# A change to a kernel

A Trainium2 kernel in raw Bass. Each change is traced through the code before it is run; then its result is given, and at the end why.

## The inputs

The reference program's inputs, by name, type and shape:

~~~text
x: float32 [4, 1024, 256]
ctx_1024: float32 [4, 154, 256]
mask_BxSxS2_if1: int32 [4, 1024, 154]
L0_attn_Wd_q_w: float32 [256, 128]
L0_attn_Wd_q_b: float32 [128]
L0_attn_Wu_q_w: float32 [128, 256]
L0_attn_Wu_q_b: float32 [256]
L0_attn_Wq_r_w: float32 [128, 256]
L0_attn_Wq_r_b: float32 [256]
L0_attn_Wk_r_w: float32 [256, 256]
L0_attn_Wk_r_b: float32 [256]
L0_attn_Wd_kv_w: float32 [256, 128]
L0_attn_Wd_kv_b: float32 [128]
L0_attn_Wu_k_w: float32 [128, 256]
L0_attn_Wu_k_b: float32 [256]
L0_attn_Wu_v_w: float32 [128, 256]
L0_attn_Wu_v_b: float32 [256]
L0_attn_Wo_w: float32 [256, 256]
L0_attn_Wo_b: float32 [256]
L0_xattn_W0: float32 [256, 256]
L0_xattn_b0: float32 [256]
L0_xattn_W1: float32 [256, 256]
L0_xattn_b1: float32 [256]
L0_xattn_W2: float32 [256, 256]
L0_xattn_b2: float32 [256]
L0_xattn_W3: float32 [256, 256]
L0_xattn_b3: float32 [256]
L0_ffn_choice_w: float32 [8, 256]
L0_ffn_w1: float32 [8, 256, 512]
L0_ffn_w2: float32 [8, 512, 256]
~~~

## The kernel

This version passes the check below. Parts that the changes do not touch are left out, as marked.

~~~python
from contextlib import ExitStack
import numpy as np
import concourse.bass as bass
from concourse import mybir
F32 = mybir.dt.float32
BF16 = mybir.dt.bfloat16
I32 = mybir.dt.int32
U32 = mybir.dt.uint32
ALU = mybir.AluOpType
ACT = mybir.ActivationFunctionType
AX = mybir.AxisListType
P = 128
B, S, D = 4, 1024, 256
H = 16
HD = D // H
SK = 154
SKR = SK - P
T = S // P
C = D // P
N = 512
HALVES = S // N
LAT = 128
E, F = 8, 512
CAP = S * 2 // E
EPS = 1e-5
TERMS = [(0, 0), (0, 1), (0, 2), (1, 0), (1, 1), (2, 0)]
KQ = HD * len(TERMS)
KM = KQ + 3
MASKED = -float(2 ** 120)
SCALE_SELF = float(1.0 / np.sqrt(np.float32(H + LAT + LAT)))
SCALE_CROSS = float(1.0 / np.sqrt(np.float32(HD)))
G = 2
TILES = G * HALVES
NG = H // G
V32 = 32
TURN_IN = [("xT", "D")] * 4
LATENTS = [("ctq", "D")] * 2 + [("ctkv", "D")] * 2
TURN_CTX = [("ctxT", "D")]
VALUES = [("v", "D")] * 4 + [("kx", "D"), ("vx", "D"), ("vxr", "D")]
FRONT = TURN_IN + LATENTS + TURN_CTX + [("q", "D")] * 8 + [("k", "D")] * 8 + VALUES
MID = ([("o", "D")] * T + [("oT", "DA"[n % 2]) for n in range(4)] + [("y", "D")] * 4
       + [("x1T", "DA"[n % 2]) for n in range(4)] + [("qx", "D")] * 4)
OX = [("ox", "D")] * T
OXT = [("oxT", "DA"[n % 2]) for n in range(4)]
YX = [("yx", "D")] * 4
X2T = [("x2T", "DA"[n % 2]) for n in range(4)]
LOGIT = [("logit", "D")]
BACK = OX + OXT + YX + X2T + LOGIT
WOVEN = ([("q", "D")] * 4 + OX + [("q", "D")] * 4 + TURN_CTX + OXT + [("k", "D")] * 4 + YX + [("k", "D")] * 4
         + X2T + LOGIT + VALUES)
class Plan:
    def __init__(self, *stages):
        self.items = sum(stages, [])
        self.start = sum(([sum(map(len, stages[:n]))] * len(stage) for n, stage in enumerate(stages)), [])
    def nth(self, name, n=0):
        return [i for i, (item, _) in enumerate(self.items) if item == name][n]
    def taken(self, engine, upto):
        return sum(e == engine for _, e in self.items[:upto])
FIRST, EACH, LAST = Plan(FRONT), Plan(MID + TURN_IN + LATENTS, WOVEN), Plan(MID, BACK)
class Place:
    def __init__(self, plan, b=0):
        self.plan, self.b, self.nth, self.waited = plan, b, plan.nth, {}
    def made(self, upto):
        before = 0 if self.plan is FIRST else self.b * len(EACH.items) + len(FRONT)
        return before + (upto + START)
    def taken(self, engine, upto):
        ahead = 10 ** 6
        before = (0 if self.plan is FIRST
                  else self.b * EACH.taken(engine, ahead) + FIRST.taken(engine, ahead))
        return before + (self.plan.taken(engine, upto) + START)
    def bank(self, idx):
        return (idx - self.plan.start[idx]) % 8
# ... lines 73 to 76 left out
PIECES = 13
RING = 4
PIECES_OF = [len(range(i, PIECES, RING)) for i in range(RING)]
SM_SELF, SM_CROSS = H * T * HALVES, H * 3
ST_SELF, ST_CROSS = NG * HALVES * T * G, NG * (TILES + 1)
LAG = 2
# ... lines 83 to 99 left out
    banks, before, free = [], [], [3, 4]
# ... lines 101 to 110 left out
TURN_SELF, TURN_CROSS = 3, 4
START = 2
COPIED = 16
BITS = 30
COLS = 5
UNITS = 2 * B
ORDER_SELF = schedule(SM_SELF // NG, ST_SELF // NG, 12, TURN_SELF)
ORDER_CROSS = schedule(SM_CROSS // NG, ST_CROSS // NG, 18, TURN_CROSS)
BANKS_SELF, BEFORE_SELF = score_banks(ORDER_SELF)
BANKS_CROSS, BEFORE_CROSS = score_banks(ORDER_CROSS)
SM_ALL, ST_ALL = SM_SELF + SM_CROSS, ST_SELF + ST_CROSS
def decoder_block(nc, a, out):
    ctx = ExitStack()
    with ctx:
        def sb(name, shape, dt=F32):
            return ctx.enter_context(nc.sbuf_tensor(name, shape, dt))
        def sem(name):
            return ctx.enter_context(nc.semaphore(name))
        def dram(name, shape, dt):
            return nc.dram_tensor(name, shape, dt, kind="Internal").ap()
        PS = ctx.enter_context(nc.psum_tensor("banks", [P, 8, N], F32))
# ... lines 132 to 157 left out
        brow = sb("brow", [P, 4, D])
# ... lines 159 to 162 left out
        xT = sb("xT", [P, C, S])
# ... lines 164 to 175 left out
        V = sb("V", [P, T, H, V32])
# ... lines 177 to 184 left out
        xb = sb("xb", [P, T, D])
# ... lines 186 to 218 left out
        BE = B * E
# ... lines 220 to 258 left out
        late = early.rearrange("p (b t d) -> p b t d", b=2, d=D)
        fin = [z, xb, late[:, 0], late[:, 1]]
        fmv = sb("fmv", [P, B, T, 2])
        frstd = sb("frstd", [P, B, T])
        fshift = sb("fshift", [P, B, T])
        s_wa = sem("latent_weights_loaded")
        s_wb = sem("front_weights_loaded")
        s_w = sem("weights_loaded")
        s_ms = sem("memory_set")
        s_mi = sem("mask_loaded")
        s_on = sem("ones_loaded")
        s_x = sem("x_loaded")
        s_id = sem("identities_ready")
        s_pool = sem("pool_chain")
        s_dve = sem("dve_chain")
        s_act = sem("act_chain")
        s_item = sem("product_ready")
        s_evd = sem("product_taken_by_dve")
        s_eva = sem("product_taken_by_act")
        s_mask = sem("mask_ready")
        s_xb = sem("residual_ready")
        s_p1 = sem("part1_ready")
        s_p2 = sem("rest_ready")
# ... lines 282 to 303 left out
        ROWS_P = lambda ap: ap.rearrange("(t p) d -> p t d", p=P)
        def wait(eng, semaphore, value):
            eng.wait_ge(semaphore, value)
        def wait_apart(eng, *waits):
            values = [v if isinstance(v, int) else eng.to_reg(v) for v in waits[1::2]]
            eng.wait_ge(s_id, 1)
            for semaphore, value in zip(waits[0::2], values):
                eng.wait_ge(semaphore, value)
        from_one = [s_xb, s_item, s_mask, s_p2, s_evd, s_eva, s_x2, s_nt, s_ne, s_gt, s_y, s_si, s_te, s_ye,
                    s_pk, s_pe2] + s_pw + s_nl
        @blk.sync
        def _(sp):
            for semaphore in from_one:
                sp.sem_inc(semaphore, START)
            def load_x(b):
                if not isinstance(b, int):
                    wait_apart(sp, s_pu, (b - 1) * ST_ALL + ST_SELF)
                sp.dma_start(x[:, :, :], ROWS_P(a["x"][bass.ds(b * S, S), :])).then_inc(s_x, 16)
                sp.dma_start(cx[:, 0, :], a["ctx"][bass.ds(b * SK, P), :]).then_inc(s_x, 16)
                sp.dma_start(cx[0:SKR, 1, :], a["ctx"][bass.ds(b * SK + P, SKR), :]).then_inc(s_x, 16)
            def load_mask(b):
                sp.dma_start(mask_i[:, :, :], a["mask"][bass.ds(b * S, S), :].rearrange("(t p) d -> p t d", p=P)
                             ).then_inc(s_mi, 16)
            chunks = lambda name: a[name].rearrange("(c p) n -> p c n", p=P)
            load_x(0)
            for semaphore, loads in (
                (s_wa, [(bcol[:, :], a["bias_columns"]), (wdq[:, :, :], chunks("Wd_q")),
                        (wdkv[:, :, :], chunks("Wd_kv"))]),
                (s_wb, [(wqr[:, :], a["Wq_r"]), (wuq[:, :], a["Wu_q"]), (cosT[:, :], a["cos"]),
                        (sinT[:, :], a["sin"]), (wkr[:, :, :], chunks("Wk_r")), (wuk[:, :], a["Wu_k"]),
                        (wuv[:, :], a["Wu_v"]), (w1x[:, :, :], chunks("W1T")), (w2x[:, :, :], chunks("W2T")),
                        (brow[:, :, :], a["bias_rows"].rearrange("a r d -> a (r d)").to_broadcast([P, 4 * D])
                         .rearrange("p (r d) -> p r d", r=4))]),
                (s_w, [(wo[:, :, :], chunks("Wo")), (w0[:, :, :], chunks("W0T")), (w3[:, :, :], chunks("W3T")),
                       (wch[:, :, :], chunks("choiceT"))]),
            ):
                for dst, src in loads:
                    sp.dma_start(dst, src).then_inc(semaphore, 16)
            load_mask(0)
            def store_piece(b, i, dst, cols):
                sp.wait_ge(s_p4, b * PIECES + i + 1)
                for k in range(3):
                    sp.dma_start(dst[k], part[:, i % RING, k, 0:cols]).then_inc(s_pw[i % RING], 16)
            def stored(b, i):
                wait_apart(sp, *[w for r in range(RING) for w in (
                    s_pw[r], 48 * (b * PIECES_OF[r] + len(range(r, i + 1, RING))) + START)])
            def rows_of(parts, c, half):
                rows = parts.rearrange("k (h c d) n -> k c h d n", c=C, d=HD // C)
                return [rows[k, c, :, :, half * N:(half + 1) * N] for k in range(3)]
            def load_stack(dst, parts, mc, which, s):
                for t, term in enumerate(TERMS):
                    src = parts[term[which], mc * P:(mc + 1) * P, :].rearrange("(h d) n -> d h n", d=HD)
                    sp.dma_start(dst[t * HD:(t + 1) * HD, mc * 8:(mc + 1) * 8, :], src).then_inc(s, 16)
            def load_minus_max(b, n, g):
# ... lines 358 to 361 left out
            def store_front(b, pieces):
                for i in pieces:
                    store_piece(b, i, rows_of(q_parts if i < 4 else k_parts, i % 2, i % 4 // 2), N)
            def load_q(b):
                stored(b, 3)
                load_stack(qst, q_parts, 0, 0, s_ql[0])
            def store_keys(b):
                store_front(b, (6, 7))
                stored(b, 7)
                wait_apart(sp, s_xb, b * 2 + 1 + START)
                load_stack(kst, k_parts, 0, 1, s_kl[0])
                load_stack(kst, k_parts, 1, 1, s_kl[1])
                sp.dma_start(kst[KQ:KM, :, :].rearrange("p h (a n) -> p (h a) n", n=P),
                             onesb[0:KM - KQ, :].rearrange("p (a n) -> p a n", a=1).to_broadcast(
                                 [KM - KQ, H * T, P])).then_inc(s_on, 16)
                load_stack(qst, q_parts, 1, 0, s_ql[1])
                store_piece(b, 8, [kx_parts[:, k, :, :].rearrange("p c n -> p (c n)") for k in range(3)], C * SK)
                stored(b, 8)
                for c in range(C):
                    for t, term in enumerate(TERMS):
                        src = kx_parts[:, term[1], c, :].rearrange("(h d) n -> d h n", d=HD)
                        sp.dma_start(kxst[t * HD:(t + 1) * HD, c * 8:(c + 1) * 8, 0:SK], src).then_inc(s_kx, 16)
            def batch(b, more):
                for g in range(NG):
                    load_minus_max(b, g, g)
                if more:
                    load_x(b + 1)
                wait_apart(sp, s_ql[0], b * 192 + 96, s_ql[1], b * 192 + 96)
                for i in range(9, 13):
                    mc, half = (i - 9) // 2, (i - 9) % 2
                    store_piece(b, i, [q_parts[k, mc * P:(mc + 1) * P, half * N:(half + 1) * N]
                                       for k in range(3)], N)
                    if i % 2 == 0:
                        stored(b, i)
                        load_stack(qst, q_parts, mc, 0, s_ql[mc])
                for g in range(NG):
                    load_minus_max(b, NG + g, g)
                if more:
                    at = Place(EACH, b)
                    wait_apart(sp, s_item, at.made(at.nth("ox", T - 1) + 1))
                    load_mask(b + 1)
                    wait_apart(sp, s_ql[0], b * 192 + 192, s_ql[1], b * 192 + 192, s_kl[0], b * 96 + 96,
                               s_kl[1], b * 96 + 96, s_kx, b * 192 + 192)
                    store_front(b + 1, range(6))
                    load_q(b + 1)
                    store_keys(b + 1)
                wait_apart(sp, s_ln, (b * 2 + 2) * T)
                sp.dma_start(ROWS_P(x2_rows[bass.ds(b * S, S), :]), z[:, :, :]).then_inc(s_x2, 16)
            store_front(0, range(6))
            load_q(0)
            store_keys(0)
            with sp.Fori(0, B - 1) as b:
                batch(b, True)
            batch(B - 1, False)
            sp.wait_ge(s_pu, B * ST_ALL)
            def load_expert(e, i):
                sp.dma_start(we1[i], a["w1"][bass.ds(e, 1), :, :].rearrange("a (c p) f -> p (a c) f", p=P)
                             ).then_inc(s_we[i], 16)
                sp.dma_start(we2[i], a["w2"][bass.ds(e, 1), :, :].rearrange("a (c p) d -> p (a c) d", p=P)
                             ).then_inc(s_we[i], 16)
            load_expert(0, 0)
# ... lines 423 to 427 left out
            for b in range(B):
                sp.wait_ge(s_sc[b], E * 32 + COPIED)
                sp.dma_start(fin[b][:, :, :], ROWS_P(acc_rows[b * S:(b + 1) * S, :])).then_inc(s_al[b], 16)
            for b in range(B):
                sp.wait_ge(s_fl, b + 1)
                sp.dma_start(ROWS_P(out[b * S:(b + 1) * S, :]), fin[b][:, :, :]).then_inc(s_out, 16)
            sp.wait_ge(s_out, B * 16)
            sp.wait_ge(s_x2, B * 16 + START)
        @blk.gpsimd
        def _(pool):
# ... lines 438 to 463 left out
            pool.memset(maskb[:, :, SK:160], MASKED).then_inc(s_ms, 1)
            def split(b, i, cols):
                p, r = i % 2, i % RING
                pool.wait_ge(s_p1, b * PIECES + i + 1)
                pool.tensor_tensor(rest[:, p, 0:cols], full[:, p, 0:cols], part[:, r, 0, 0:cols],
                                   ALU.subtract).then_inc(s_p2, 1)
                pool.wait_ge(s_p3, b * PIECES + i + 1)
                pool.tensor_tensor(part[:, r, 2, 0:cols], rest[:, p, 0:cols], part[:, r, 1, 0:cols],
                                   ALU.subtract).then_inc(s_p4, 1)
            def rsqrt(b, n):
                pool.wait_ge(s_z, b * 2 + n + 1)
                pool.tensor_tensor(rstd[:, :], ve[:, :], mhalf[:, :], ALU.pow).then_inc(s_rs, 1)
            def residual(b, at):
                wait_apart(pool, s_x, b * 48 + 48)
                if at is not None:
                    wait_apart(pool, s_evd, at.taken("D", at.nth("yx", 3) + 1))
                pool.tensor_tensor(xb[:, :, :], x[:, :, :], brow[:, 1:2, :].to_broadcast([P, T, D]),
                                   ALU.add).then_inc(s_xb, 1)
            def mask_bias(b):
                wait_apart(pool, s_mi, b * 16 + 16)
                pool.tensor_scalar(maskb[:, :, 0:SK], mask_i[:, :, :], 0.0, MASKED, ALU.is_equal,
                                   ALU.mult).then_inc(s_mask, 1)
            def batch(b, more):
                rsqrt(b, 0)
                pool.wait_ge(s_ln, b * 2 * T + T)
                pool.tensor_tensor(xb[:, :, :], z[:, :, :], brow[:, 3:4, :].to_broadcast([P, T, D]),
                                   ALU.add).then_inc(s_xb, 1)
                for i in range(9, 13):
                    split(b, i, N)
                if more:
                    for i in range(6):
                        split(b + 1, i, N)
                rsqrt(b, 1)
                if more:
                    residual(b + 1, Place(EACH, b))
                    for i in (6, 7):
                        split(b + 1, i, N)
                    split(b + 1, 8, C * SK)
                    mask_bias(b + 1)
            pool.wait_ge(s_wb, 160)
            residual(0, None)
            for i in range(9):
                split(0, i, C * SK if i == 8 else N)
            mask_bias(0)
            with pool.Fori(0, B - 1) as b:
                batch(b, True)
            batch(B - 1, False)
            pool.wait_ge(s_x2, B * 16 + START)
            for b in range(B):
                rows = slice(b * S, (b + 1) * S)
                pool.dma_start(acc_rows[rows, :], x2_rows[rows, :]).then_inc(s_sc[b], COPIED)
            for b in range(B):
                pool.wait_ge(s_sc[b], COPIED)
            def gather(b, half):
                for j in range(2):
                    pool.indirect_dma_start(xg[b][:, j, :], None, x2_rows,
                                            bass.IndirectOffsetOnAxis(tok_g[half][:, b, j:j + 1], 0)
                                            ).then_inc(s_g[b], 16)
            def scatter(b, half):
                for j in range(2):
                    pool.indirect_dma_start(acc_rows, bass.IndirectOffsetOnAxis(tok_s[half][:, b, j:j + 1], 0),
                                            yg[b][:, j, :], None, compute_op=ALU.add).then_inc(s_sc[b], 16)
            def experts(i, last):
                for u in range(UNITS):
                    half, b = divmod(u, B)
                    more = not (last and half == 1)
                    if b == 0:
                        wait_apart(pool, s_tk, i * 4 + half * 2 + (3 if more else 2))
# ... lines 532 to 546 left out
        def _(act):
            def taken_before(at, idx):
                act.wait_ge(s_item, at.made(idx + 1))
            def copy_item(at, idx, dst, cols=N):
                taken_before(at, idx)
                act.activation(dst, PS[:, at.bank(idx), 0:cols], ACT.Copy).then_inc(s_eva, 1)
            def part1(at, b, i, cols):
                p, r = i % 2, i % RING
                act.wait_ge(s_evd, at.taken("D", at.piece(i) + 1))
                act.wait_ge(s_pw[r], 48 * (b * PIECES_OF[r] + (i // RING)) + START)
                act.activation(part[:, r, 0, 0:cols], full[:, p, 0:cols], ACT.Copy).then_inc(s_p1, 1)
# ... lines 558 to 561 left out
            def attention(b, n0, units, scale):
                per = units // NG
                banks = BANKS_CROSS if n0 else BANKS_SELF
                for n in range(units + LAG + 1):
                    if n < units:
                        act.wait_ge(s_st, b * ST_ALL + n0 + n + 1)
                        if n0 + n >= 4:
                            act.wait_ge(s_pu, b * ST_ALL + n0 + n - 3)
                        act.activation(pT[:, n % 4, :], PS[:, banks[n], :], ACT.Exp,
                                       scale=scale).then_inc(s_ex, 1)
                    m = n - LAG - 1
                    if m >= 0 and m % per == per - 1:
                        k = m // per
                        act.wait_ge(s_pu, b * ST_ALL + n0 + m + 1)
                        if n0 == 0 and k == 0:
                            act.wait_ge(s_mask, b + 1 + START)
                        act.activation(oT[:, k, :], PS[:, 5 + k % 2, :],
                                       ACT.Copy).then_inc(s_ave, 1)
            def parts(at, b, i0, i1):
                for i in range(i0, i1 + 1):
                    if i < i1:
                        part1(at, b, i, C * SK if i == 8 else N)
                    if i > i0:
                        part2(b, i - 1, C * SK if i == 9 else N)
            def turned_half(at, name):
                for n in (1, 3):
                    copy_item(at, at.nth(name, n), xT[:, n // 2, (n % 2) * N:(n % 2 + 1) * N])
            def batch(b, more):
                at = Place(EACH if more else LAST, b)
                attention(b, 0, ST_SELF, SCALE_SELF)
                turned_half(at, "oT")
                turned_half(at, "x1T")
                parts(at, b, 9, 13)
                attention(b, ST_SELF, ST_CROSS, SCALE_CROSS)
                if more:
                    parts(at, b + 1, 0, 2)
                turned_half(at, "oxT")
                if more:
                    parts(at, b + 1, 2, 8)
                turned_half(at, "x2T")
                act.wait_ge(s_evd, at.taken("D", at.nth("logit") + 1))
                act.activation(lge[:, :, :], lg[:, :, :], ACT.Exp).then_inc(s_le, 1)
                if more:
                    parts(at, b + 1, 8, 9)
            parts(Place(FIRST), 0, 0, 9)
            with act.Fori(0, B - 1) as b:
                batch(b, True)
            batch(B - 1, False)
            with act.Fori(0, E // 2) as i:
                for u in range(UNITS):
                    k = u % 2
                    act.wait_ge(s_y, i * UNITS + u - 1 + START)
                    for fh in range(2):
# ... lines 615 to 623 left out
        FRONT_STEPS = 4
        DVE_STEPS = FRONT_STEPS + NG * (4 + 3) + 2 * (T + 2) + 4
        @blk.vector
        def _(dve):
# ... lines 628 to 632 left out
            def ready(at, idx):
                dve.wait_ge(s_item, at.made(idx + 1))
            def copy_item(at, idx, dst, cols=N):
                ready(at, idx)
                dve.tensor_copy(dst, PS[:, at.bank(idx), 0:cols]).then_inc(s_evd, 1)
            def full_free(b, i):
                dve.wait_ge(s_p2, b * PIECES + max(0, i - 1) + START)
            def roped(at, b, i):
                half, name, c0 = i % 4 // 2, "qk"[i // 4], (2, 6)[i // 4]
                idx = at.nth(name, 4 * half)
                cols = slice(half * N, (half + 1) * N)
                dve.wait_ge(s_evd, at.taken("D", idx))
                for c in range(C):
                    ready(at, idx + c)
                    dve.scalar_tensor_tensor(out=by_cos[:, c, :], in0=PS[:, at.bank(idx + c), :],
                                             scalar=bcol[:, c0 + 2 + c:c0 + 3 + c], in1=cosT[:, cols],
                                             op0=ALU.add, op1=ALU.mult)
                    dve.scalar_tensor_tensor(out=by_sin[:, c, :], in0=PS[:, at.bank(idx + c), :],
                                             scalar=bcol[:, c0 + 2 + c:c0 + 3 + c], in1=sinT[:, cols],
                                             op0=ALU.add, op1=ALU.mult).then_inc(s_evd, 1)
                dve.wait_ge(s_evd, at.taken("D", idx + 2))
                dve.tensor_tensor(by_cos[:, 0, :], by_cos[:, 0, :], by_sin[:, 1, :], ALU.subtract)
                link(dve.tensor_tensor(by_cos[:, 1, :], by_cos[:, 1, :], by_sin[:, 0, :], ALU.add))
                for c in range(C):
                    full_free(b, i + c)
                    ready(at, idx + 2 + c)
                    dve.scalar_tensor_tensor(out=full[:, c, :], in0=PS[:, at.bank(idx + 2 + c), :],
                                             scalar=bcol[:, c0 + c:c0 + c + 1], in1=by_cos[:, c, :],
                                             op0=ALU.add, op1=ALU.add).then_inc(s_evd, 1)
            def attention(b, n0, g0, order, cross):
                sm_group = (SM_CROSS if cross else SM_SELF) // NG
                for what, n in order:
                    if what == "smax":
                        dve.wait_ge(s_sm, b * SM_ALL + n0 + n + 1)
                        g, k = divmod(n, sm_group)
                        if cross:
                            j, t0, nt = k // 3, 3 * (k % 3), min(3, T - 3 * (k % 3))
                            dve.tensor_reduce(nmf[:, t0:t0 + nt, j:j + 1],
                                              PS[:, n % 3, 0:nt * SK].rearrange("p (t k) -> p t k", k=SK),
                                              AX.X, ALU.max, negate=True).then_inc(s_smu, 1)
                        else:
                            j, t, half = k // (T * HALVES), k // HALVES % T, k % HALVES
                            dve.tensor_reduce(mh[:, 0, t, j, half:half + 1], PS[:, n % 3, :],
                                              AX.X, ALU.max).then_inc(s_smu, 1)
                        if k == sm_group - 1:
                            p = (g0 + g) % 2
                            dve.wait_ge(s_smu, b * SM_ALL + n0 + n + 1)
                            if not cross:
                                link(dve.tensor_reduce(nmf[:, :, :], mh[:, 0, :, :, :], AX.X, ALU.max,
                                                          negate=True))
                            dve.wait_ge(s_nt, b * 2 * NG + max(0, g0 + g - 1) + START)
                            link(dve.tensor_copy(nmp[:, p, :, 0:G], nmf[:, :, :]))
                            link(dve.tensor_tensor(nmr[:, :, :], nmf[:, :, :], nmp[:, p, :, 0:G],
                                                      ALU.subtract))
                            link(dve.tensor_copy(nmp[:, p, :, G:2 * G], nmr[:, :, :]))
                            dve.tensor_tensor(nmp[:, p, :, 2 * G:3 * G], nmr[:, :, :], nmp[:, p, :, G:2 * G],
                                              ALU.subtract).then_inc(s_nm, 1)
                    elif what == "turn":
                        dve.wait_ge(s_nt, b * 2 * NG + g0 + n + 1 + START)
                        m = g0 + n
                        dve.wait_ge(s_nl[m % 2], 48 * (b * NG + m // 2) + START)
                        dve.tensor_copy(nmT[:, m % 2, :], PS[0:3 * G, 7, :].bitcast(BF16)).then_inc(s_ne, 1)
            def heads_out(at, b, name, n0, n1):
                if n0 == 0:
                    if name == "ox":
                        dve.wait_ge(s_xb, b * 2 + 2 + START)
                    else:
                        dve.wait_ge(s_x2, b * 16 + START)
                for n in range(n0, n1):
                    idx, (chunk, c) = at.nth(name, n), divmod(n, 4)
                    ready(at, idx)
                    heads = PS[:, at.bank(idx), :].rearrange("p (h a k) -> p a h k", a=HALVES, k=V32)
                    sums = rz[:, n % 2, :].rearrange("p (a h) -> p a h", a=HALVES)
                    link(dve.reciprocal(sums, heads[:, :, :, HD]))
                    for a in range(HALVES):
                        ins = dve.tensor_tensor(
                            z[:, a * 4 + c, chunk * P:(chunk + 1) * P].rearrange("p (h k) -> p h k", k=HD),
                            heads[:, a, :, 0:HD],
                            sums[:, a, :].rearrange("p (h k) -> p h k", k=1).to_broadcast([P, H // 2, HD]), ALU.mult)
                    ins.then_inc(s_evd, 1)
            def residual_sum(at, name):
                for k in range(4):
                    idx = at.nth(name, k)
                    ready(at, idx)
                    dve.tensor_tensor(z[:, 2 * k:2 * k + 2, :],
                                      PS[:, at.bank(idx), :].rearrange("p (t d) -> p t d", t=2),
                                      xb[:, 2 * k:2 * k + 2, :], ALU.add).then_inc(s_evd, 1)
                    dve.wait_ge(s_evd, at.taken("D", idx + 1))
                    for t in (2 * k, 2 * k + 1):
                        ins = dve.bn_stats(st6[:, t, :], z[:, t, :])
# ... lines 723 to 725 left out
                link(ins)
                dve.tensor_scalar(ve[:, :], mv[:, :, 1], EPS, None, ALU.add).then_inc(s_z, 1)
            def normalise(b, n):
                dve.wait_ge(s_rs, b * 2 + n + 1)
                for t in range(T):
                    dve.tensor_scalar(z[:, t, :], z[:, t, :], mv[:, t, 0:1], rstd[:, t:t + 1],
                                      ALU.subtract, ALU.mult).then_inc(s_ln, 1)
            def turn_in(at):
                for n in range(4):
                    copy_item(at, at.nth("xT", n), xTf[:, n // 2, (n % 2) * N:(n % 2 + 1) * N])
            def latents(at):
                for name, dst, col in (("ctq", ctq, 0), ("ctkv", ctkv, 1)):
                    for half in range(HALVES):
                        idx = at.nth(name, half)
                        ready(at, idx)
                        dve.tensor_scalar(dst[:, half * N:(half + 1) * N], PS[:, at.bank(idx), :],
                                          bcol[:, col:col + 1], None, ALU.add).then_inc(s_evd, 1)
            def turned_half(at, name):
                for n in (0, 2):
                    copy_item(at, at.nth(name, n), xT[:, n // 2, (n % 2) * N:(n % 2 + 1) * N])
            def turn_ctx(at):
                copy_item(at, at.nth("ctxT"), cxT[:, :, :].rearrange("p c n -> p (c n)"), C * SK)
            def values(at, b):
                for k in range(4):
                    idx = at.nth("v", k)
                    ready(at, idx)
                    for t in range(2):
                        ins = dve.tensor_tensor(
                            V[:, 2 * k + t, :, 0:HD],
                            PS[:, at.bank(idx), t * D:(t + 1) * D].rearrange("p (h d) -> p h d", d=HD),
                            brow[:, 0, :].rearrange("p (h d) -> p h d", d=HD), ALU.add)
                    ins.then_inc(s_evd, 1)
                idx = at.nth("kx")
                ready(at, idx)
                full_free(b, 8)
                for c in range(C):
                    ins = dve.tensor_scalar(full[:, 0, c * SK:(c + 1) * SK],
                                            PS[:, at.bank(idx), c * SK:(c + 1) * SK],
                                            bcol[:, 10 + c:11 + c], None, ALU.add)
                ins.then_inc(s_evd, 1)
                idx = at.nth("vx")
                ready(at, idx)
                dve.tensor_tensor(Vx[:, :, 0:HD], PS[:, at.bank(idx), 0:D].rearrange("p (h d) -> p h d", d=HD),
                                  brow[:, 2, :].rearrange("p (h d) -> p h d", d=HD), ALU.add).then_inc(s_evd, 1)
                idx = at.nth("vxr")
                ready(at, idx)
                for j in range(TILES):
                    rows = slice(V32 * j, V32 * j + SKR)
                    ins = dve.tensor_tensor(
                        Vr[rows, :, 0:HD],
                        PS[rows, at.bank(idx), 0:D].rearrange("p (g j d) -> p g j d", j=G, d=HD)[:, :, j // HALVES, :],
                        brow[rows, 2, :].rearrange("p (g j d) -> p g j d", j=G, d=HD)[:, :, j // HALVES, :], ALU.add)
                ins.then_inc(s_evd, 1)
            def softmax_experts(at, b):
                idx = at.nth("logit")
                ready(at, idx)
                lgp = PS[:, at.bank(idx), 0:T * E].rearrange("p (t e) -> p t e", e=E)
                link(dve.tensor_reduce(lgm[:, :], lgp, AX.X, ALU.max))
                dve.tensor_tensor(lg[:, :, :], lgp,
                                  lgm[:, :].rearrange("p (t e) -> p t e", e=1).to_broadcast([P, T, E]),
                                  ALU.subtract).then_inc(s_evd, 1)
                dve.wait_ge(s_le, b + 1)
                link(dve.tensor_reduce(lgs[:, :], lge[:, :, :], AX.X, ALU.add))
                link(dve.reciprocal(lgm[:, :], lgs[:, :]))
                link(dve.tensor_tensor(prob[:, :, bass.ds(b * E, E)], lge[:, :, :],
                                       lgm[:, :].rearrange("p (t e) -> p t e", e=1).to_broadcast([P, T, E]),
                                       ALU.mult))
            def batch(b, more):
                at = Place(EACH if more else LAST, b)
                chain["before"], chain["steps"] = b * DVE_STEPS + FRONT_STEPS, 0
                attention(b, 0, 0, ORDER_SELF, False)
                heads_out(at, b, "o", 0, T)
                turned_half(at, "oT")
                residual_sum(at, "y")
                normalise(b, 0)
                turned_half(at, "x1T")
                for i in range(9, 13):
                    idx = at.piece(i)
                    ready(at, idx)
                    full_free(b, i)
                    c = (i - 9) // 2
                    dve.tensor_scalar(full[:, i % 2, :], PS[:, at.bank(idx), :], bcol[:, 12 + c:13 + c], None,
                                      ALU.add).then_inc(s_evd, 1)
                if more:
                    turn_in(at)
                    latents(at)
                attention(b, SM_SELF, NG, ORDER_CROSS, True)
                if more:
                    roped(at, b + 1, 0)
                heads_out(at, b, "ox", 0, T)
                if more:
                    roped(at, b + 1, 2)
                    turn_ctx(at)
                turned_half(at, "oxT")
                if more:
                    roped(at, b + 1, 4)
                residual_sum(at, "yx")
                if more:
                    roped(at, b + 1, 6)
                normalise(b, 1)
                turned_half(at, "x2T")
                softmax_experts(at, b)
                if more:
                    values(at, b + 1)
                assert chain["steps"] == DVE_STEPS - (0 if more else FRONT_STEPS)
            dve.wait_ge(s_id, 1)
            at = Place(FIRST)
            turn_in(at)
            dve.wait_ge(s_wa, 48)
            latents(at)
            turn_ctx(at)
            dve.wait_ge(s_wb, 160)
            for i in range(0, 8, 2):
                roped(at, 0, i)
            dve.wait_ge(s_ms, 1)
            values(at, 0)
            assert chain["steps"] == FRONT_STEPS
            with dve.Fori(0, B - 1) as b:
                batch(b, True)
            batch(B - 1, False)
# ... lines 846 to 850 left out
            def over_tiles(ap):
                return ap.rearrange("p (t n) -> p t n", t=1).to_broadcast([P, T, BE])
            def per_expert(ap):
                return PS[:, ap, 0:BE]
# ... lines 855 to 899 left out
            def take_choice(e, half, link):
# ... lines 901 to 906 left out
                link(dve.scalar_tensor_tensor(out=tokf3, in0=col(1), scalar=float(P), in1=col(0),
                                              op0=ALU.mult, op1=ALU.add))
                dve.tensor_scalar(tok_g[half][:, :, :], tokf3, 0.0, None, ALU.add).then_inc(s_tk, 1)
                link(dve.tensor_tensor(gate[half][:, :, :], col(2), col(3), ALU.add))
                link(dve.tensor_tensor(gate[half][:, :, :], gate[half][:, :, :], col(4), ALU.add))
# ... lines 912 to 931 left out
            STEPS = 2 * 3
# ... lines 933 to 957 left out
            for b in range(B):
# ... lines 959 to 964 left out
                link_r(ins)
                dve.tensor_scalar(frstd[:, b, :], fmv[:, b, :, 1], EPS, None, ALU.add).then_inc(s_fz, 1)
                dve.wait_ge(s_fr, b + 1)
                dve.scalar_tensor_tensor(out=fshift[:, b, :], in0=fmv[:, b, :, 0], scalar=-1.0,
                                         in1=frstd[:, b, :], op0=ALU.mult, op1=ALU.mult).then_inc(s_fb, 1)
        @blk.tensor
        def _(pe):
            def wait_taken(at, engine, upto):
                count = at.plan.taken(engine, upto)
                if count > at.waited.get(engine, -1):
                    at.waited[engine] = count
                    pe.wait_ge({"A": s_eva, "D": s_evd}[engine], at.taken(engine, upto))
            def item(at, idx):
                old = idx - 8
# ... lines 979 to 981 left out
            def taken_upto(at, idx):
                wait_taken(at, "A", idx)
                wait_taken(at, "D", idx)
            def turn_tokens(at, name, src, per_tile=None):
                for n in range(4):
                    idx = at.nth(name, n)
                    for k in range(4):
                        t = 4 * (n % 2) + k
                        if per_tile is not None and n % 2 == 0:
                            per_tile(n // 2, t)
                        if k == 0:
                            ps = item(at, idx)
                        ins = pe.transpose(ps[:, k * P:(k + 1) * P], src[:, t, (n // 2) * P:(n // 2 + 1) * P],
                                           ident[:, :])
                    ins.then_inc(s_item, 1)
# ... lines 997 to 1101 left out
            def close_stage(b, cross):
                pe.wait_ge(s_smu, b * SM_ALL + (SM_ALL if cross else SM_SELF))
                pe.wait_ge(s_ex, b * ST_ALL + (ST_ALL if cross else ST_SELF))
                pe.wait_ge(s_ave, b * 2 * NG + (2 if cross else 1) * NG)
                pe.wait_ge(s_ne, b * 2 * NG + (2 if cross else 1) * NG + START)
            def o_tiles(at, name, n0, n1):
                for n in range(n0, n1):
                    idx, (chunk, c) = at.nth(name, n), divmod(n, 4)
                    ps = item(at, idx)
                    for k in range(4):
                        ins = pe.transpose(ps[:, k * P:(k + 1) * P], oT[:, chunk * 4 + k, c * P:(c + 1) * P],
                                           ident[:, :])
                    ins.then_inc(s_item, 1)
            def turn_heads(at, o_name, t_name):
                turn_tokens(at, t_name, z, lambda chunk, t: wait_taken(
                    at, "D", at.nth(o_name, chunk * 4 + t % 4) + 1))
            def output(at, t_name, y_name, w):
                taken_upto(at, at.nth(t_name, 3) + 1)
                for k in range(4):
                    idx = at.nth(y_name, k)
                    ps = item(at, idx)
                    for t in (2 * k, 2 * k + 1):
                        for c in range(C):
                            ins = pe.matmul(ps[:, (t % 2) * D:(t % 2 + 1) * D], xT[:, c, t * P:(t + 1) * P],
                                            w[:, c, :], start=(c == 0), stop=(c == C - 1))
                    ins.then_inc(s_item, 1)
            def turn_in(at, b):
                pe.wait_ge(s_x, b * 48 + 48)
                turn_tokens(at, "xT", x)
            def turn_ctx(at):
                ps = item(at, at.nth("ctxT"))
                for c in range(C):
                    pe.transpose(ps[:, c * SK:c * SK + P], cx[:, 0, c * P:(c + 1) * P], ident[:, :])
                    ins = pe.transpose(ps[:, c * SK + P:(c + 1) * SK], cx[0:SKR, 1, c * P:(c + 1) * P],
                                       ident[0:SKR, 0:SKR])
                ins.then_inc(s_item, 1)
            def latents(at):
                taken_upto(at, at.nth("xT", 3) + 1)
                for name, w in (("ctq", wdq), ("ctkv", wdkv)):
                    for half in range(HALVES):
                        project(at, at.nth(name, half), w, xTf, half, 0)
            def operands(at, name, half):
                latent, up = (ctq, wuq) if name == "q" else (ctkv, wuk)
                taken_upto(at, at.nth("ctkv", 1) + 1)
                idx = at.nth(name, 4 * half)
                cols = slice(half * N, (half + 1) * N)
                for m in range(C):
                    if name == "k":
                        project(at, idx + m, wkr, xTf, half, m)
                    else:
                        pe.matmul(item(at, idx + m), wqr[:, m * P:(m + 1) * P], latent[:, cols],
                                  start=True, stop=True).then_inc(s_item, 1)
                for m in range(C):
                    pe.matmul(item(at, idx + 2 + m), up[:, m * P:(m + 1) * P], latent[:, cols],
                              start=True, stop=True).then_inc(s_item, 1)
            def values(at):
                for k in range(4):
                    ps = item(at, at.nth("v", k))
                    for t in (2 * k, 2 * k + 1):
                        ins = pe.matmul(ps[:, (t % 2) * D:(t % 2 + 1) * D], ctkv[:, t * P:(t + 1) * P], wuv[:, :],
                                        start=True, stop=True)
                    ins.then_inc(s_item, 1)
                ps = item(at, at.nth("kx"))
                taken_upto(at, at.nth("ctxT") + 1)
                for m in range(C):
                    for c in range(C):
                        ins = pe.matmul(ps[:, m * SK:(m + 1) * SK], w1x[:, c, m * P:(m + 1) * P], cxT[:, c, :],
                                        start=(c == 0), stop=(c == C - 1))
                ins.then_inc(s_item, 1)
                ps = item(at, at.nth("vx"))
                for c in range(C):
                    ins = pe.matmul(ps[:, 0:D], cxT[:, c, 0:P], w2x[:, c, :], start=(c == 0), stop=(c == C - 1))
                ins.then_inc(s_item, 1)
                ps = item(at, at.nth("vxr"))
                for j in range(TILES):
                    for c in range(C):
                        ins = pe.matmul(ps[V32 * j:V32 * j + SKR, 0:D], cxT[:, c, P:SK], w2x[:, c, :],
                                        start=(c == 0), stop=(c == C - 1), tile_position=(0, V32 * j),
                                        skip_group_check=True)
                ins.then_inc(s_item, 1)
            def batch(b, more):
                at = Place(EACH if more else LAST, b)
                taken_upto(at, 0)
                attention(b, 0, 0, 0, ORDER_SELF, False)
                close_stage(b, False)
                o_tiles(at, "o", 0, T)
                turn_heads(at, "o", "oT")
                output(at, "oT", "y", wo)
                pe.wait_ge(s_ln, b * 2 * T + T)
                turn_tokens(at, "x1T", z)
                taken_upto(at, at.nth("x1T", 3) + 1)
                for i in range(4):
                    project(at, at.nth("qx", i), w0, xT, i % 2, i // 2)
                if more:
                    turn_in(at, b + 1)
                    latents(at)
                taken_upto(at, at.nth("ctkv" if more else "qx", -1) + 1)
                attention(b, SM_SELF, ST_SELF, NG, ORDER_CROSS, True)
                close_stage(b, True)
                if more:
                    operands(at, "q", 0)
                o_tiles(at, "ox", 0, T)
                if more:
                    operands(at, "q", 1)
                    turn_ctx(at)
                turn_heads(at, "ox", "oxT")
                if more:
                    operands(at, "k", 0)
                output(at, "oxT", "yx", w3)
                if more:
                    operands(at, "k", 1)
                pe.wait_ge(s_ln, b * 2 * T + 2 * T)
                turn_tokens(at, "x2T", z)
                taken_upto(at, at.nth("x2T", 3) + 1)
                ps = item(at, at.nth("logit"))
                for t in range(T):
                    for c in range(C):
                        ins = pe.matmul(ps[:, t * E:(t + 1) * E], xT[:, c, t * P:(t + 1) * P], wch[:, c, :],
                                        start=(c == 0), stop=(c == C - 1))
                ins.then_inc(s_item, 1)
                if more:
                    values(at)
            pe.wait_ge(s_id, 1)
            at = Place(FIRST)
            turn_in(at, 0)
            pe.wait_ge(s_wa, 48)
            latents(at)
            turn_ctx(at)
            pe.wait_ge(s_wb, 160)
            for name in "qk":
                for half in range(HALVES):
                    operands(at, name, half)
            values(at)
            pe.wait_ge(s_w, 64)
            pe.wait_ge(s_ms, 1)
            with pe.Fori(0, B - 1) as b:
                batch(b, True)
# ... lines 1239 to 1243 left out
            def prefix(src):
# ... lines 1245 to 1249 left out
                return ins
            pe.wait_ge(s_evd, Place(LAST, B - 1).taken("D", len(LAST.items)))
            with pe.Fori(0, BITS) as n:
                pe.wait_ge(s_in, n + 1)
# ... lines 1254 to 1329 left out
    at = lambda n: g["L0_attn_" + n]
# ... lines 1331 to 1349 left out
def kernel(**inputs):
# ... lines 1351 to 1354 left out
    args = {n: nc.dram_tensor(f"in_{n}", v.shape, mybir.dt.from_np(v.dtype), kind="ExternalInput").ap()
            for n, v in arrays.items()}
    out = nc.dram_tensor("out", (B * S, D), F32, kind="ExternalOutput").ap()
# ... lines 1358 to 1361 left out
~~~

## The check

Each version is built for the chip and then run in the instruction-level simulator with its race detector on. The run must end, and the outputs must be finite and agree with the reference within bounds. A version can fail by a data race, a semaphore race, a deadlock, NaN or inf, wrong values, a read of memory that it has not written, or a refusal by the build. The simulator fills memory that was never written with NaN and refuses most reads of bytes that still belong to an earlier tile.

## Change 1, to the kernel above

~~~diff
--- before.py
+++ after.py
@@ -43,11 +43,10 @@
 OX = [("ox", "D")] * T
 OXT = [("oxT", "DA"[n % 2]) for n in range(4)]
 YX = [("yx", "D")] * 4
-X2T = [("x2T", "DA"[n % 2]) for n in range(4)]
+X2T = [("x2T", "D")] * 4
 LOGIT = [("logit", "D")]
 BACK = OX + OXT + YX + X2T + LOGIT
-WOVEN = ([("q", "D")] * 4 + OX + [("q", "D")] * 4 + TURN_CTX + OXT + [("k", "D")] * 4 + YX + [("k", "D")] * 4
-         + X2T + LOGIT + VALUES)
+WOVEN = [("q", "D")] * 8 + [("k", "D")] * 4 + OX + [("k", "D")] * 4 + TURN_CTX + OXT + YX + VALUES + X2T + LOGIT
 class Plan:
     def __init__(self, *stages):
         self.items = sum(stages, [])
@@ -268,6 +267,7 @@
         s_mi = sem("mask_loaded")
         s_on = sem("ones_loaded")
         s_x = sem("x_loaded")
+        s_xl = sem("residual_loaded")
         s_id = sem("identities_ready")
         s_pool = sem("pool_chain")
         s_dve = sem("dve_chain")
@@ -321,6 +321,8 @@
                 sp.dma_start(x[:, :, :], ROWS_P(a["x"][bass.ds(b * S, S), :])).then_inc(s_x, 16)
                 sp.dma_start(cx[:, 0, :], a["ctx"][bass.ds(b * SK, P), :]).then_inc(s_x, 16)
                 sp.dma_start(cx[0:SKR, 1, :], a["ctx"][bass.ds(b * SK + P, SKR), :]).then_inc(s_x, 16)
+            def load_residual(b):
+                sp.dma_start(xb[:, :, :], ROWS_P(a["x"][bass.ds(b * S, S), :])).then_inc(s_xl, 16)
             def load_mask(b):
                 sp.dma_start(mask_i[:, :, :], a["mask"][bass.ds(b * S, S), :].rearrange("(t p) d -> p t d", p=P)
                              ).then_inc(s_mi, 16)
@@ -340,6 +342,7 @@
                 for dst, src in loads:
                     sp.dma_start(dst, src).then_inc(semaphore, 16)
             load_mask(0)
+            load_residual(0)
             def store_piece(b, i, dst, cols):
                 sp.wait_ge(s_p4, b * PIECES + i + 1)
                 for k in range(3):
@@ -368,7 +371,6 @@
             def store_keys(b):
                 store_front(b, (6, 7))
                 stored(b, 7)
-                wait_apart(sp, s_xb, b * 2 + 1 + START)
                 load_stack(kst, k_parts, 0, 1, s_kl[0])
                 load_stack(kst, k_parts, 1, 1, s_kl[1])
                 sp.dma_start(kst[KQ:KM, :, :].rearrange("p h (a n) -> p (h a) n", n=P),
@@ -405,6 +407,8 @@
                     store_front(b + 1, range(6))
                     load_q(b + 1)
                     store_keys(b + 1)
+                    wait_apart(sp, s_evd, at.taken("D", at.nth("yx", 3) + 1))
+                    load_residual(b + 1)
                 wait_apart(sp, s_ln, (b * 2 + 2) * T)
                 sp.dma_start(ROWS_P(x2_rows[bass.ds(b * S, S), :]), z[:, :, :]).then_inc(s_x2, 16)
             store_front(0, range(6))
@@ -473,11 +477,9 @@
             def rsqrt(b, n):
                 pool.wait_ge(s_z, b * 2 + n + 1)
                 pool.tensor_tensor(rstd[:, :], ve[:, :], mhalf[:, :], ALU.pow).then_inc(s_rs, 1)
-            def residual(b, at):
-                wait_apart(pool, s_x, b * 48 + 48)
-                if at is not None:
-                    wait_apart(pool, s_evd, at.taken("D", at.nth("yx", 3) + 1))
-                pool.tensor_tensor(xb[:, :, :], x[:, :, :], brow[:, 1:2, :].to_broadcast([P, T, D]),
+            def residual(b):
+                wait_apart(pool, s_xl, b * 16 + 16)
+                pool.tensor_tensor(xb[:, :, :], xb[:, :, :], brow[:, 1:2, :].to_broadcast([P, T, D]),
                                    ALU.add).then_inc(s_xb, 1)
             def mask_bias(b):
                 wait_apart(pool, s_mi, b * 16 + 16)
@@ -491,20 +493,18 @@
                 for i in range(9, 13):
                     split(b, i, N)
                 if more:
-                    for i in range(6):
+                    for i in range(8):
                         split(b + 1, i, N)
                 rsqrt(b, 1)
                 if more:
-                    residual(b + 1, Place(EACH, b))
-                    for i in (6, 7):
-                        split(b + 1, i, N)
                     split(b + 1, 8, C * SK)
                     mask_bias(b + 1)
+                    residual(b + 1)
             pool.wait_ge(s_wb, 160)
-            residual(0, None)
             for i in range(9):
                 split(0, i, C * SK if i == 8 else N)
             mask_bias(0)
+            residual(0)
             with pool.Fori(0, B - 1) as b:
                 batch(b, True)
             batch(B - 1, False)
@@ -594,15 +594,12 @@
                 parts(at, b, 9, 13)
                 attention(b, ST_SELF, ST_CROSS, SCALE_CROSS)
                 if more:
-                    parts(at, b + 1, 0, 2)
+                    parts(at, b + 1, 0, 8)
                 turned_half(at, "oxT")
                 if more:
-                    parts(at, b + 1, 2, 8)
-                turned_half(at, "x2T")
+                    parts(at, b + 1, 8, 9)
                 act.wait_ge(s_evd, at.taken("D", at.nth("logit") + 1))
                 act.activation(lge[:, :, :], lg[:, :, :], ACT.Exp).then_inc(s_le, 1)
-                if more:
-                    parts(at, b + 1, 8, 9)
             parts(Place(FIRST), 0, 0, 9)
             with act.Fori(0, B - 1) as b:
                 batch(b, True)
@@ -811,22 +808,20 @@
                     latents(at)
                 attention(b, SM_SELF, NG, ORDER_CROSS, True)
                 if more:
-                    roped(at, b + 1, 0)
+                    for i in (0, 2, 4):
+                        roped(at, b + 1, i)
                 heads_out(at, b, "ox", 0, T)
                 if more:
-                    roped(at, b + 1, 2)
+                    roped(at, b + 1, 6)
                     turn_ctx(at)
                 turned_half(at, "oxT")
-                if more:
-                    roped(at, b + 1, 4)
                 residual_sum(at, "yx")
                 if more:
-                    roped(at, b + 1, 6)
+                    values(at, b + 1)
                 normalise(b, 1)
-                turned_half(at, "x2T")
+                for n in range(4):
+                    copy_item(at, at.nth("x2T", n), xT[:, n // 2, (n % 2) * N:(n % 2 + 1) * N])
                 softmax_experts(at, b)
-                if more:
-                    values(at, b + 1)
                 assert chain["steps"] == DVE_STEPS - (0 if more else FRONT_STEPS)
             dve.wait_ge(s_id, 1)
             at = Place(FIRST)
@@ -1200,16 +1195,16 @@
                 close_stage(b, True)
                 if more:
                     operands(at, "q", 0)
+                    operands(at, "q", 1)
+                    operands(at, "k", 0)
                 o_tiles(at, "ox", 0, T)
                 if more:
-                    operands(at, "q", 1)
+                    operands(at, "k", 1)
                     turn_ctx(at)
                 turn_heads(at, "ox", "oxT")
-                if more:
-                    operands(at, "k", 0)
                 output(at, "oxT", "yx", w3)
                 if more:
-                    operands(at, "k", 1)
+                    values(at)
                 pe.wait_ge(s_ln, b * 2 * T + 2 * T)
                 turn_tokens(at, "x2T", z)
                 taken_upto(at, at.nth("x2T", 3) + 1)
@@ -1219,8 +1214,6 @@
                         ins = pe.matmul(ps[:, t * E:(t + 1) * E], xT[:, c, t * P:(t + 1) * P], wch[:, c, :],
                                         start=(c == 0), stop=(c == C - 1))
                 ins.then_inc(s_item, 1)
-                if more:
-                    values(at)
             pe.wait_ge(s_id, 1)
             at = Place(FIRST)
             turn_in(at, 0)
~~~

### Trace

1. Hunks in order.
- `X2T` goes wholly to engine "D". `WOVEN` becomes q8, k4, ox8, k4, ctxT, oxT4, yx4, VALUES7, x2T4, logit. This moves banks, `s_item`, `s_evd` and `s_eva` targets.
- New semaphore `s_xl` and new `load_residual(b)`, a DMA of x rows into `xb`. It is called for batch 0 after `load_mask(0)`, and for b+1 after `store_keys(b + 1)` and a wait on `s_evd`.
- `store_keys` loses `wait_apart(sp, s_xb, b * 2 + 1 + START)`.
- Pool `residual(b)` now waits for `s_xl` and adds `brow[:, 1:2]` to `xb` in place. It moves behind split 8 and `mask_bias`, in the front and in `batch`.
- ACT: parts 0 to 7 precede oxT and part 8 follows it. The x2T copies are dropped.
- DVE: roped 0, 2, 4 precede ox and roped 6 follows it. `values` comes before `normalise(b, 1)`, and DVE copies all four x2T items.
- PE: the operands and values calls are moved to match.

2. Do the three engines agree on the new item order? PE issues q0-7, k0-3, ox, k4-7, ctxT, oxT, yx, values, x2T, logit. This is exactly `WOVEN`. The relative indices are q 0-7, k 8-11, ox 12-19, k 20-23, ctxT 24, oxT 25-28, yx 29-32, VALUES 33-39, x2T 40-43, logit 44. DVE takes them in the same order. ACT takes only oxT 1 and 3 (26, 28) in this stage. DVE makes four x2T copies, matching four "D" entries. The counts agree. Chain steps are only reordered, since `values` prints no `link`, so the `chain["steps"]` assertion keeps its sum as far as the printed lines show.

3. Can the earlier `roped(at, b + 1, 4)` hang on the ring of stores? SP starts `store_front(b + 1, range(6))` only after `s_item` covers ox 7, at index 19 (the body of `item` is partly left out, but `old = idx - 8` names index 11, which is k item 3). Item 11 is taken in roped 4 with c=1, after `full_free(b, 5)`, which wants `s_p2` at 13(b+1)+4+START: first subtractions of pieces 0 to 3.
Part1 of pieces 0 to 3 needs only earlier-batch stores in `s_pw`: for i=0 the target is 48·4(b+1)+START, met by pieces 0, 4, 8 and 12 of batch b. Those stores come before SP's ox wait. Pool's split 3 needs split 2 finished, and so part2(2), which ACT calls in iteration i=3 after part1(3). ACT stops at part1(4), waiting for the store of new piece 0, but pieces 0 to 3 have already reached `s_p2`. DVE therefore finishes roped 4, PE produces ox 7, SP stores piece 0, and ACT goes on. No cycle closes here.

4. What follows ox? Roped 6 needs `s_p2` for pieces 4 and 5. Their part1 needs the stores of pieces 0 and 1, which SP now issues. ACT then reaches oxT 1 and 3 after part 7. Pool runs splits 0 to 7 and then `rsqrt(b, 1)`, which waits for `s_z` from the DVE sum over yx.
That sum needs oxT from ACT, which does not wait for this rsqrt. DVE does `values` next: kx waits `full_free(b, 8)`, satisfied by split 6. ACT part1(8) waits for kx taken. Pool's split 8 comes after the rsqrt and feeds SP's piece 8. `normalise(b, 1)` waits only for `s_rs`. This part also progresses.

5. Are the moved writes safe? PE reads `xT` for yx before the x2T items, and each DVE copy waits through `ready` for its x2T item. PE's logit calls `taken_upto(at, at.nth("x2T", 3) + 1)`. `Vx` and `Vr` are rewritten after `close_stage(b, True)` and after later PE items. `V` belongs to the self stage, already past. These accesses have an order through `s_item`.

6. Who writes `xb` before the new DMA? For b+1, its last reader is the sum over yx 3, covered by `wait_apart(sp, s_evd, at.taken("D", at.nth("yx", 3) + 1))`. Pool's earlier write of x1 plus `brow[:, 3:4]` was waited for by DVE in `heads_out` "ox" (`s_xb` at 2b+2+START), before that same sum. The DMA is ordered after both. `s_xl` rises by 16 per load, and Pool waits for 16, 32, 48, 64: one load in flight at a time, full increments. The Trainium skill's page on DMA says only the full count means landed, and the full count is awaited.

7. Does `load_x` still need the lost `s_xb` wait? `residual` no longer reads `x`. PE's xT transposes are the printed reader, so that purpose is gone.

8. Did that wait have another purpose? It held the kst loads behind Pool's residual, and these feed `s_kl`. DVE reads `xb` in `residual_sum(at, "y")`: `ready(at, idx)`, then `dve.tensor_tensor(z..., PS..., xb..., ALU.add)`. Between the batch's start and that read, the DVE waits printed are `s_sm`, `s_smu`, `s_nt`, `s_nl`, `s_x2` in `heads_out` "o", `s_item` and `s_evd`. None is `s_xb`. In the old version the kst loads carried the residual's completion into the attention inputs; that link is removed.

9. Does another route carry it? Batch 0: Pool runs splits 0 to 8, `mask_bias(0)`, then `residual(0)` with `s_xb` rising to 3.
- ACT's `act.wait_ge(s_mask, b + 1 + START)` waits for value 3, posted by mask_bias, which now precedes the residual. It formerly followed it, so that route is lost as well.
- `s_p4` of piece 8 is earlier than the residual too.
- Pool's next signal is `s_rs` from `rsqrt(0, 0)`, which waits for `s_z`, produced after the y sum.
- The only printed `s_xb` wait left is `heads_out` "ox", value 2b+2+START = 4, after the y sum.
Nothing after residual(0) on Pool reaches DVE before its read. PE's attention, `load_minus_max` and the middle of `residual_sum` are partly left out; the printed lines place the y read directly after `ready`.

10. Other trips. For b=1, Pool's residual(1) sits at the end of loop trip 0, after mask_bias(1); DVE's y sum of batch 1 has only the same waits. Batch 3 is alike. The DMA's completion is known to Pool through `s_xl`. In time the attention stage is long and the add probably lands first, so numbers may be right; a race detector asks for an ordering, which is missing.

11. Weighing: item order, the ring, banks and the new DMA's overwrite hold. The fault is the `xb` pair: Pool's in-place add against DVE's read for y, with its order removed by both the deleted `s_xb` wait and the move behind `mask_bias`. It exists already in batch 0. The forecast is a data race on `xb`; wrong values would need an unlikely late add.

Verdict before the run: it fails with a data race (chance of passing: 6 in 100).

### Result

The version failed with a data race.

~~~text
RaceCondition: Single-core race (core 0)
READ(xb) without proper synchronization with prior op WRITE(xb) which is Pool instruction #44, but this READ is only synchronized with Pool instructions through #43.
Prior Instruction I-838 :  PL TensorTensor wait:S[residual_loaded]>=16 out=[dt.float32@xb_set:[[2048, 128], [1, 2048]]] in=[dt.float32@xb_set:[[2048, 128], [1, 2048]], dt.float32@brow_set+256:[[1024, 128], [0, 8], [1, 256]]] op=AluOpType.add  update:S[residual_ready]++1
Current Instruction I-5625 : DVE TensorTensor wait:S[product_ready]>=R[DVE_tmp_5622] out=[dt.float32@z_set:[[2048, 128], [1, 512]]] in=[dt.float32@banks_set+2048:[[4096, 128], [1, 512]], dt.float32@xb_set:[[2048, 128], [1, 512]]] op=AluOpType.add  update:S[product_taken_by_dve]++1
~~~

## Trying a fix

Steps 8 and 9 found this fault. Pool #44, I-838, is `residual(0)`, whose `s_xb` post raises the count to 3; DVE's I-5625 is the first y sum, knowing Pool only through #43. DVE must itself await `b * 2 + 1 + START`; `heads_out` has `b`.

~~~diff
--- before.py
+++ after.py
@@ -696,4 +696,5 @@
                     else:
                         dve.wait_ge(s_x2, b * 16 + START)
+                        dve.wait_ge(s_xb, b * 2 + 1 + START)
                 for n in range(n0, n1):
                     idx, (chunk, c) = at.nth(name, n), divmod(n, 4)
~~~

The "o" call precedes every y sum, and values 3, 5, 7 and 9 are exactly the posts of `residual(b)`. Pool's next post follows `s_z`, hence this wait, so no semaphore race is expected. Pool reaches the residual without needing the y sum of the same batch, so no cycle closes. The sum over yx keeps its "ox" wait. A second fault in the reordered items or the left-out lines is the remaining risk. Chance of passing: 85 in 100.

The patched version failed with a data race.

~~~text
RaceCondition: Single-core race (core 0)
WRITE(kst) without proper synchronization with prior op READ(kst) which is PE instruction #1691, but this WRITE is only synchronized with PE instructions through #1690. The current op is SDMA packets on HWDGE queue of SP (qSPDynamicHW) engines 0,1,2,3,4,5,6,7,8,9,10,11,12,13,14,15 (#198 on engine 0).
Prior Instruction I-12612 :  PE Matmult wait:S[product_taken_by_dve]>=R[PE_tmp_12609] out=[dt.float32@banks_set:[[4096, 128], [1, 128]]] in=[dt.float32@ident_set:[[128, 128], [1, 128]], dt.float32@kst_set+6144:[[8192, 128], [1, 128]]] start_tensor_calc=True stop_tensor_calc=True is_transpose=True tile_size=(128, 128) tile_position=(0, 0) 
[cut]
~~~

### A second try, on top of the first

The `xb` race is gone; another that it hid shows. PE #1691, I-12612, transposes float32 data in `kst_set`. The cut message omits the writing instruction's line, but its SP queue and the `kst` write point to `store_keys`. In `WOVEN`, ctxT now follows the last k item. `stored(b, 7)` therefore proves PE only through k, likely #1690, and the next transpose, `cx[:, 0, ...]` into bank 24 % 8 = 0, likely is #1691. So `cx` likely lies inside `kst`; `load_x` waiting for the self stage fits this. Formerly ctxT preceded the last eight k and q stores' final four items, so piece 7 carried the order. SP must await ctxT in `s_item` before `store_keys(b + 1)`. The front already turns ctx before q and k.

~~~diff
--- before.py
+++ after.py
@@ -407,4 +407,5 @@
                     store_front(b + 1, range(6))
                     load_q(b + 1)
+                    wait_apart(sp, s_item, at.made(at.nth("ctxT") + 1))
                     store_keys(b + 1)
                     wait_apart(sp, s_evd, at.taken("D", at.nth("yx", 3) + 1))
~~~

The wait covers all four ctx transposes, since the post sits on the last one. PE reaches ctxT after ox and k items whose DVE copies need only stores of pieces 0 and 1, already issued by SP, so no cycle closes. Later `s_item` posts follow the counted ones on PE. The remaining risk is another shared buffer in left-out lines, as `values` now precedes x2T and logit, so piece 8 no longer proves those finished. Chance of passing: 68 in 100.

The patched version passed the check.

The message and the pass bear out that #1691 belongs to ctxT: it transposes from `kst_set` into bank 0, and of the transposes behind the last k item the one of `cx` is the first, and it starts bank 0. The lines that place `cx` in `kst_set` are left out, and the patched version was not run on a chip. The first try says that DVE "must itself await" the residual; that is too strong, since any chain of waits from the residual's post to the y read would do. "Formerly ctxT preceded the last eight k and q stores' final four items": the passing `WOVEN` puts ctxT after all eight q items and before the eight k items. The patch cures both races, but also holds stores 6 and 7 for ctxT, where the kst loads alone need it; behind `stored(b, 7)` it would hold less.

## Why change 1 failed

Engines run independently unless a semaphore orders them, as the Trainium skill's overview says. In the passing kernel the SP wait for `s_xb` and the residual's earlier place in Pool's queue protected the y read. DVE's new wait covers the residual DMA too, since Pool waits for `s_xl` before its add.

The second fault follows another rule: bytes that two tensors share may be overwritten from another engine only once a signal that shows their last reader complete has been awaited, directly or through other engines. In `batch` the store of the last k piece proves what PE issued up to that k item, and nothing behind it. In the passing kernel ctxT stood before the k items, so that store covered it. The deleted `s_xb` wait covered it too: the residual of batch b+1 waited for the sum over yx 3, an item that PE issues after ctxT. The new `WOVEN` keeps the engines' item order consistent and loses the first order; the deletion loses the second.

A chip has the same missing orders: a late add gives wrong sums, and an early kst load would spoil context values still to be read. How often is not run.

The trace in hindsight. The forecast of a data race on `xb` was right, and steps 8 and 9 decided it. The message settles step 9's doubt about the unseen `attention` lines for this pair: none carries the order. Step 10's remark that the numbers "may be right" was a guess, not run; the DMA that it adds is covered in the patched version by the `s_xb` wait.

Step 11 says that the item order holds. That is false: the three engines agree on it, as step 2 shows, but moving ctxT behind the last k items, together with deleting the `s_xb` wait, took away the order that the kst loads needed. Step 8 named one purpose of that wait and missed this one. Step 5 checked moved writes and did not ask what the stores of pieces 6 and 7 had proved about PE before. The overlap of `cx` with `kst` is made in left-out lines and shows only in the second message, so the printed code alone could only raise the question; `load_x` waiting for the end of the self stage was the hint.

To carry over. When a change deletes a semaphore wait, or moves a producer or a reader later in its engine's queue, list the accesses that relied on that order, to any buffer and to memory that may share its bytes. For each pair by two engines, or by compute instructions of one engine other than PE, in which one writes, find a signal that shows the earlier access complete and is awaited, directly or through other engines, before the later one, or an explicit drain between the two on the same engine. An indirect order through another engine's loads or a later item in the same queue vanishes without any edit at the place that relied on it.
